# Graph edge aggregation, two-layer MLP, residual add and row normalization

A Trainium2 kernel in raw Bass, and a series of changes to it. Each change is traced through the code, then its result is given.

The tensor engine sums edge features with one-hot matmuls into `sum_ps`, the scalar engine copies each batch into `sums`, and a second matmul with `place` puts it into `turn_ps`. The vector engine adds that into a window of `agg_t`. Nodes are handled in 16 pieces, ten big ones and then `A`, `B`, `C_`, `ODD`, `E` and `END`: once a piece's groups are added, two matmul layers run, and the result is added to twice the prepared `x` rows and normalized per row. The vector engine's checks set `flag`, which selects a general path when the edge order does not fit the windows. The engines run the same batch loop side by side, and counted semaphores alone order them.

## The inputs

The reference program's inputs, by name, type and shape:

~~~text
x: float32 [6250, 128]
src: int32 [106250]
dst: int32 [106250]
edge_attr_128: float32 [106250, 128]
L0_gnn_u: float32 [64, 16]
L0_gnn_W1: float32 [272, 256]
L0_gnn_b1: float32 [256]
L0_gnn_W2: float32 [256, 128]
L0_gnn_b2: float32 [128]
~~~

## The kernel

This version passes the check below. Parts that the changes do not touch are left out, as marked.

~~~python
from contextlib import ExitStack
import concourse.bass as bass
from concourse import mybir
ALU = mybir.AluOpType
ACT = mybir.ActivationFunctionType
AX_X = mybir.AxisListType.X
F32 = mybir.dt.float32
I32 = mybir.dt.int32
P = 128
WIN = 32
R = 3
C = 4
ROWS = 128
TILES = C * R
SPAN = 112
EDGES_WIN = R * ROWS
EDGES_GRP = C * EDGES_WIN
SLOTS = 12
PAIR = 2
BUFFERS = 5
AHEAD = 5
IT = 6
BASE_PITCH = 8
BLOCK = 512
J = BLOCK // P
EPS = 1e-5
GEN_TILES = 10
COMPLETE_AT = [6, 12, 18, 24, 30, 36, 40, 46, 52, 58, 60, 64, 66, 67, 68]
SINGLE0 = 66
LATE_LOAD_AT = [2, 3, 4, 5, 7, 8]
LATE_TURN_STEP = [3, 5, 6]
LATE_SUM_STEP = [5, 6, 7]
def gnn_resnorm_kernel(nc: bass.Bass, x: bass.AP, dst: bass.AP, edges: bass.AP, u: bass.AP,
                       w1: bass.AP, b1: bass.AP, w2: bass.AP, b2: bass.AP, out: bass.AP):
    n_nodes, d = x.shape
    n_edges = edges.shape[0]
    d_glob = u.shape[1]
    hid = w1.shape[1]
    m_chunks = hid // P
    assert d == P and hid % P == 0 and w1.shape[0] == 2 * d + d_glob
    full_grp = n_edges // EDGES_GRP
    rest_edges = n_edges - full_grp * EDGES_GRP
# ... lines 43 to 61 left out
    A, B, C_, ODD, E, END = range(n_big, n_pieces)
    LAST = n_big - 1
    x_slot = [sum(p[2] for p in pieces[:n]) for n in range(n_pieces)]
    x_slots = sum(p[2] for p in pieces)
    complete_at = COMPLETE_AT + [n_grp]
    assert len(complete_at) == n_pieces
    least_at = [(complete_at[n], pieces[n + 1][0]) for n in range(n_pieces - 1)]
    batch_first = list(range(0, SINGLE0, PAIR)) + list(range(SINGLE0, n_grp)) + [n_grp]
    n_batch = len(batch_first) - 1
    def groups(b):
        return range(batch_first[b], batch_first[b + 1])
    hidden_step = [batch_first.index(c) for c in complete_at]
    out_step = [min(h + 1, n_batch) for h in hidden_step]
    y_step = out_step
    moments_step = [o + (n < LAST) for n, o in enumerate(out_step)]
    root_step = [m + 1 for m in moments_step]
    scale_step = root_step
    pool_scaled = range(LAST, E)
    assert all(a < b for a, b in zip(hidden_step, hidden_step[1:])) and hidden_step[END] == n_batch
    made_by = [min(b + 3 + sum(hidden_step[n] <= b for n in range(AHEAD - 2)), n_batch) for b in range(n_batch)]
    late_parts = [(A, B), (C_, ODD), (E, END)]
    turns = sorted([(1 if n == 0 else out_step[n - 1], (n,)) for n in range(n_big)]
                   + list(zip(LATE_TURN_STEP, late_parts)))
    x_order = [n for _, part in turns for n in part]
    turned_at = {part[0]: k for k, (_, part) in enumerate(turns)}
    x_load_at = {1: 0} | {complete_at[n - 1]: n for n in range(1, n_big)}
    hidden_x_step = [max(h - 1, turns[turned_at[n]][0] + 1) for n, h in enumerate(hidden_step[:n_big])]
    last_x_step = hidden_x_step[LAST]
# ... lines 90 to 96 left out
    with ExitStack() as ctx:
        def sb(name, shape, dt=F32):
            return ctx.enter_context(nc.sbuf_tensor(name, shape, dt))
        def psum(name, shape):
            return ctx.enter_context(nc.psum_tensor(name, shape, F32))
        def sem(name):
            return ctx.enter_context(nc.semaphore(name))
# ... lines 104 to 160 left out
        def rows(n, buffer):
            _, p, j = pieces[n]
            return buffer[0:p, x_slot[n]:x_slot[n] + j]
        def hidden_bank(n, m):
            _, p, j = pieces[n]
            if n < n_big:
                return hid_ps[m][:]
            bank, at = {A: (hid_ps[0], 0), B: (hid_ps[1], 0), C_: (keep_ps[0], 0), ODD: (xt_ps, 0),
                        E: (keep_ps[1], 0), END: ((xt_ps, 2 * P), (keep_ps[1], P))[m]}[n]
            return bank[:, at + m * p * j:at + (m + 1) * p * j]
        def late_cols(n):
            node0, p, j = pieces[n]
            return slice(node0 - late0, node0 - late0 + p * j)
        def part_cols(k):
            return slice(late_cols(late_parts[k][0]).start, late_cols(late_parts[k][-1]).stop)
        def hidden_out(n, m):
            _, p, j = pieces[n]
            to = hid_t[:, n % 2, m] if n < n_big else hid_t_late[:, (n - n_big) % 3, m, 0:p * j]
            return to
        def out_bank(n):
            return {B: hid_ps[0], ODD: hid_ps[0], E: hid_ps[1]}.get(n, out_ps)
        pad_set = sem("pad_set")
        dst_landed = sem("dst_landed")
        bases_landed = sem("bases_landed")
        weights_landed = sem("weights_landed")
        edges_landed = [sem(f"edges_landed{i}") for i in range(SLOTS)]
        x_landed = [sem(f"x_landed{k}") for k in range(len(turns))]
        consts_ready = sem("consts_ready")
        pool_step = sem("pool_step")
        agg_zeroed = sem("agg_zeroed")
        prep = sem("prep")
        local_made = sem("local_made")
        local_turned = sem("local_turned")
        local_t_ready = sem("local_t_ready")
        worst_ready = sem("worst_ready")
        worst_turned = sem("worst_turned")
        flag_ready = sem("flag_ready")
        bias_summed = sem("bias_summed")
        bias_ready = sem("bias_ready")
        half_b2_ready = sem("half_b2_ready")
        onehot_ready = sem("onehot_ready")
# ... lines 202 to 240 left out
        gen_out_summed = sem("gen_out_summed")
        gen_xb_ready = sem("gen_xb_ready")
        gen_y_ready = sem("gen_y_ready")
        gen_stats_ready = sem("gen_stats_ready")
        gen_moments_ready = sem("gen_moments_ready")
        gen_std_ready = sem("gen_std_ready")
        gen_rstd_ready = sem("gen_rstd_ready")
        gen_normalized = sem("gen_normalized")
        gen_stored = sem("gen_stored")
        PREP_BASE_F, PREP_EXTREME, PREP_VIOL, PREP_WORST_ROW = 2, 3, 4, 5
        rel_at, spread_at, worst_at = (slice(n * P, n * P + n_grp) for n in range(3))
        n_weights = 7
        turned_to = [xt_ps, hid_ps[0], hid_ps[1], keep_ps[0]]
        assert R * n_grp <= BLOCK and len(turned_to) == C
        WORST_STEP = out_step[1] - 2
        CHECK0 = WORST_STEP - 4
        assert out_step[0] < WORST_STEP and CHECK0 >= 0
        n_stores = 2 + (n_pieces - n_big) + 1
        block = ctx.enter_context(nc.Block())
        @block.sync
        def _(sp):
            dst_full = dst[0:full_grp * EDGES_GRP].rearrange("(g c e) -> g c e", c=C, e=EDGES_WIN)
            sp.dma_start(dst_rows[0:pad0], dst_full[0:pad0]).then_inc(dst_landed, 16)
            def load_group(g):
                slot = g % SLOTS
                if g >= SLOTS:
                    sp.wait_ge(group_summed, g - SLOTS + 1)
                if g < full_grp:
                    sp.dma_start(edge_ring[0:ROWS, slot].rearrange("p (c r) f -> p c (r f)", c=C),
                                 edges[g * EDGES_GRP:(g + 1) * EDGES_GRP, :]
                                 .rearrange("(c p r) f -> p c (r f)", c=C, p=ROWS)).then_inc(edges_landed[slot], 16)
                    return
                at = g * EDGES_GRP
# ... lines 274 to 287 left out
            def load_x(n):
                node0, p, j = pieces[n]
                sp.dma_start(rows(n, x_all).rearrange("p j f -> p (j f)"),
                             x[node0:node0 + p * j, :].rearrange("(p j) f -> p (j f)", j=j)
                             ).then_inc(x_landed[n], 16)
            def load_x_late(k):
                n = A + k
                landed = x_landed[n_big + min(k // 2, 2)]
                if n == ODD:
                    for r0, r1 in ((0, odd_cut), (odd_cut, odd_nodes)):
                        sp.dma_start(x_all[r0:r1, x_slot[n]], x[odd0 + r0:odd0 + r1, :]).then_inc(landed, 16)
                    return
                node0, p, j = pieces[n]
                sp.dma_start(rows(n, x_all).rearrange("p j f -> p (j f)"),
                             x[node0:node0 + p * j, :].rearrange("(p j) f -> p (j f)", j=j)).then_inc(landed, 16)
            load_group(0)
            sp.wait_ge(pad_set, 1)
            sp.dma_start(dst_rows[pad0:full_grp], dst_full[pad0:full_grp]).then_inc(dst_landed, 16)
            sp.dma_start(dst_rows[full_grp:n_grp].rearrange("g c e -> g (c e)")[:, 0:rest_edges],
                         dst[full_grp * EDGES_GRP:n_edges].rearrange("(o e) -> o e", o=1)).then_inc(dst_landed, 16)
# ... lines 308 to 313 left out
            def store(n0, n1):
                node0, p, j = pieces[n0]
                nodes = sum(pieces[n][1] * pieces[n][2] for n in range(n0, n1))
                src = x_all[0:p, x_slot[n0]:x_slot[n0] + (n1 - n0) * j].rearrange("p (n j) f -> p n (j f)", j=j)
                to = out[node0:node0 + nodes, :].rearrange("(n p j) f -> p n (j f)", p=p, j=j)
                cut = p if p == P else odd_cut
                sp.dma_start(to[0:cut], src[0:cut]).then_inc(stored, 16)
                if cut < p:
                    sp.dma_start(to[cut:p], src[cut:p]).then_inc(stored, 16)
            def wait_scaled(n):
                if n in pool_scaled:
                    sp.wait_ge(late_normalized, n - pool_scaled.start + 1)
                else:
                    sp.wait_ge(normalized, sum(m not in pool_scaled for m in range(n + 1)))
# ... lines 328 to 367 left out
        def _(pool):
# ... lines 369 to 372 left out
            nc.gpsimd.iota(iota[:], [[1, BLOCK]], base=0, channel_multiplier=0,
                           allow_small_or_imprecise_dtypes=True).then_inc(consts_ready, 1)
            nc.gpsimd.memset(ident[:], 0.0).then_inc(consts_ready, 1)
            pool.wait_ge(consts_ready, 2)
            nc.gpsimd.affine_select(out=ident[:], in_=ident[:], compare_op=ALU.not_equal, fill=1.0, base=0,
# ... lines 378 to 387 left out
            def add_half_b2(k):
                pool.wait_ge(x_turned, k + 1)
                for n in turns[k][1]:
                    _, p, j = pieces[n]
                    xn = rows(n, x_all)
                    nc.gpsimd.tensor_tensor(xn, xn, half_b2[0:p].unsqueeze(1).broadcast_to([p, j, d]),
                                            ALU.add).then_inc(xb_ready, 1)
            def scale_rows(n):
                _, p, j = pieces[n]
                pool.wait_ge(rstd_ready, n + 1)
                for slot in range(x_slot[n], x_slot[n] + j):
                    last = nc.gpsimd.tensor_scalar(x_all[0:p, slot], x_all[0:p, slot], mean_var[0:p, slot, 0:1],
                                                   rstd[0:p, slot:slot + 1], ALU.subtract, ALU.mult)
                last.then_inc(late_normalized, 1)
            for b in range(scale_step[END] + 1):
                for k, (turn_step, _) in enumerate(turns):
# ... lines 404 to 409 left out
        def _(act):
# ... lines 411 to 418 left out
                (b2_rows[:], b2.rearrange("(o f) -> o f", o=1).broadcast_to([P, d])),
            ]
            assert len(loads) == n_weights
            act.dma_start(base_row[0:1, 0:n_grp],
                          dst.rearrange("(o e) -> o e", o=1)[:, 0:n_edges:EDGES_GRP],
                          allow_slow_non_contiguous=True).then_inc(bases_landed, 16)
            for to, src in loads:
                act.dma_start(to, src, allow_slow_non_contiguous=True).then_inc(weights_landed, 16)
            lt = local_t[:].rearrange("p (g t) -> p t g", t=TILES)
            for c, ps in enumerate(turned_to):
                act.wait_ge(local_turned, c + 1)
                nc.scalar.copy(lt[0:ROWS, c * R:(c + 1) * R],
                               ps[0:ROWS, 0:R * n_grp].rearrange("p (r g) -> p r g", g=n_grp)).then_inc(local_t_ready, 1)
            def copy_batch(b):
                k = len(groups(b))
                act.wait_ge(group_summed, batch_first[b + 1])
                if b >= 2:
                    act.wait_ge(batch_turned, b - 1)
                w = C * WIN if b < n_batch - 1 else last_wins * WIN
                nc.scalar.copy(sums[0:w, b % 2, 0:k], sum_ps[0:w, 0:k * d].rearrange("s (k f) -> s k f", k=k)
                               ).then_inc(batch_copied, 1)
            def copy_x_t(k):
                part = turns[k][1]
                act.wait_ge(x_turned, k + 1)
                if 2 <= part[0] < n_big:
                    act.wait_ge(hidden_summed, m_chunks * (part[0] - 1))
                at = 0
                for n in part:
                    _, p, j = pieces[n]
                    to = x_t[:, n % 2] if n < n_big else x_t_late[:, late_cols(n)]
                    last = nc.scalar.copy(to.rearrange("f (p j) -> f j p", j=j),
                                          xt_ps[:, at:at + p * j].rearrange("f (j p) -> f j p", j=j))
                    at += p * j
                last.then_inc(x_t_ready, 1)
            def keep_chunk(m):
                act.wait_ge(late_x_summed, m + 1)
                nc.scalar.copy(x_hid_late[:, m], keep_ps[m][:, 0:2 * half]).then_inc(late_x_kept, 1)
            def relu(n):
                _, p, j = pieces[n]
                for m in range(m_chunks):
                    if n < n_big or n == END:
                        act.wait_ge(hidden_summed, m_chunks * n + m + 1)
                    elif n <= B:
                        act.wait_ge(late_added, m_chunks * (n - A) + m + 1)
                    else:
                        act.wait_ge(hidden_summed, m_chunks * (n + 1))
                    if m == 0 and (2 <= n < n_big or n >= n_big + 3):
                        act.wait_ge(out_summed, n - 1 if n < n_big else n - 2)
                    src = x_hid_late[:, m, late_cols(n)] if A <= n <= B else hidden_bank(n, m)
                    nc.scalar.activation(hidden_out(n, m).rearrange("h (j p) -> h j p", j=j),
                                         src.rearrange("h (p j) -> h j p", j=j), ACT.Relu,
                                         bias=bias[:, m:m + 1]).then_inc(hidden_ready, 1)
            def root(n):
                _, p, _ = pieces[n]
                act.wait_ge(moments_ready, n + 1)
                nc.scalar.activation(rows(n, std), rows(n, mean_var)[:, :, 1], ACT.Sqrt,
                                     bias=eps_col[0:p]).then_inc(std_ready, 1)
            for b in range(n_batch):
                copy_batch(b)
                if b == 0:
                    act.wait_ge(weights_landed, 16 * n_weights)
                    nc.scalar.mul(half_b2[:], b2_rows[:], 0.5).then_inc(half_b2_ready, 1)
                if b == 1:
                    act.wait_ge(bias_summed, 1)
                    for m in range(m_chunks):
                        last = nc.scalar.activation(bias[:, m:m + 1], out_ps[:, m:m + 1], ACT.Identity,
                                                    bias=b1_col[:, m:m + 1])
                    last.then_inc(bias_ready, 1)
                    act.wait_ge(bias_ready, 1)
                for n in range(LAST):
                    if root_step[n] == b:
                        root(n)
                for n in range(n_pieces):
                    if hidden_step[n] == b:
                        relu(n)
                for n in range(LAST, E):
                    if root_step[n] == b:
                        root(n)
                if LATE_SUM_STEP[0] == b:
                    for m in range(m_chunks):
                        keep_chunk(m)
                for k, (turn_step, _) in enumerate(turns):
                    if turn_step == b:
                        copy_x_t(k)
            relu(END)
            root(E)
            root(END)
            act.wait_ge(flag_ready, 1)
            general = act.value_load(flag[0:1, 0:1], min_val=0, max_val=1)
            with act.If(general > 0):
                act.wait_ge(gen_start, 1)
                def gen_piece(n, p):
                    act.wait_ge(gen_x_turned, n + 1)
                    nc.scalar.copy(x_t[:, 0, 0:p], xt_ps[:, 0:p]).then_inc(gen_x_t_ready, 1)
                    for m in range(m_chunks):
                        act.wait_ge(gen_hidden_summed, m_chunks * n + m + 1)
                        nc.scalar.activation(hid_t[:, 0, m, 0:p], hid_ps[m][:, 0:p], ACT.Relu,
                                             bias=bias[:, m:m + 1]).then_inc(gen_hidden_ready, 1)
                    act.wait_ge(gen_moments_ready, n + 1)
                    nc.scalar.activation(std[0:p, 0:1], mean_var[0:p, 0, 1:2], ACT.Sqrt,
                                         bias=eps_col[0:p]).then_inc(gen_std_ready, 1)
# ... lines 520 to 523 left out
        def _(dve):
# ... lines 525 to 530 left out
            for n, (g, least) in enumerate(least_at):
                last = nc.vector.tensor_scalar(late_base[:, n:n + 1], row_no[:], g - 0.5, float(least),
                                               ALU.is_gt, ALU.mult)
            last.then_inc(pad_set, 1)
            dve.wait_ge(pad_set, 3)
            nc.vector.tensor_reduce(least_base[:], late_base[:], AX_X, ALU.max).then_inc(pad_set, 1)
            dve.wait_ge(bases_landed, 16)
            nc.vector.tensor_scalar(bases[0:1, :].rearrange("o (k i) -> o k i", i=BASE_PITCH)[:, :, 0:IT],
                                    base_row[0:1, :].rearrange("o (k i) -> o k i", i=IT),
                                    float(n_nodes - 1), 0.0, ALU.min, ALU.max).then_inc(prep, 1)
            dve.wait_ge(dst_landed, 48)
            nc.vector.tensor_copy(base_f[0:n_grp], dst_rows[0:n_grp, :, 0]).then_inc(prep, 1)
            dve.wait_ge(prep, PREP_BASE_F)
            nc.vector.tensor_scalar(rel[0:n_grp], base_f[0:n_grp], base_f[0:n_grp, 0:1], None,
                                    ALU.subtract).then_inc(rel_ready, 1)
            for c in range(C):
                nc.vector.tensor_tensor(local_rows[0:n_grp, c], dst_rows[0:n_grp, c],
                                        base_f[0:n_grp, c:c + 1].broadcast_to([n_grp, EDGES_WIN]),
                                        ALU.subtract).then_inc(local_made, 1)
            dve.wait_ge(rel_turned, 1)
            nc.vector.tensor_scalar(rel_t[:, 0:n_grp], out_ps[0:C, rel_at], win_row[:], None,
                                    ALU.subtract).then_inc(rel_t_ready, 1)
            dve.wait_ge(rel_spread, 1)
            nc.vector.tensor_scalar(rel_cols[:], out_ps[:, spread_at], row_no[:], None,
                                    ALU.add).then_inc(rel_cols_ready, 1)
            dve.wait_ge(local_made, C)
            def make_onehot(b):
                g, k = batch_first[b], len(groups(b))
                if b >= BUFFERS:
                    dve.wait_ge(group_summed, batch_first[b - BUFFERS + 1])
                loc = local_t[0:ROWS, g * TILES:(g + k) * TILES].unsqueeze(2).broadcast_to([ROWS, k * TILES, WIN])
                cols = iota[0:ROWS, 0:WIN].unsqueeze(1).broadcast_to([ROWS, k * TILES, WIN])
                nc.vector.tensor_tensor(onehot[0:ROWS, b % BUFFERS, 0:k * TILES], cols, loc,
                                        ALU.is_equal).then_inc(onehot_ready, 1)
            def make_place(b):
                g, k = batch_first[b], len(groups(b))
                if b >= BUFFERS:
                    dve.wait_ge(batch_turned, b - BUFFERS + 1)
                if k == 1:
                    nc.vector.tensor_scalar(place[:, b % BUFFERS, 0], iota[:, 0:SPAN], rel_cols[:, g:g + 1], None,
                                            ALU.is_equal).then_inc(place_ready, 1)
                else:
                    cols = iota[:, 0:SPAN].unsqueeze(1).broadcast_to([P, k, SPAN])
                    at = rel_cols[:, g:g + k].unsqueeze(2).broadcast_to([P, k, SPAN])
                    nc.vector.tensor_tensor(place[:, b % BUFFERS, 0:k], cols, at, ALU.is_equal).then_inc(place_ready, 1)
            loaded = {}
            def load_bases(k):
                n = min(IT, n_grp - k * IT)
                _, vals = nc.values_load_multi_w_load_instructions(
                    bases[0:1, k * BASE_PITCH:k * BASE_PITCH + n], engines=[mybir.EngineType.DVE],
                    min_val=0, max_val=n_nodes - 1,
                    skip_runtime_bounds_check_because="bases were clamped to the nodes on the chip")
                return vals
            def add_batch(b):
                for i, g in enumerate(groups(b)):
                    if g % IT == 0:
                        loaded["bases"] = load_bases(g // IT)
                    if i == 0:
                        dve.wait_ge(batch_turned, b + 1)
                    if g > 0:
                        dve.wait_ge(group_added, g)
                    to = agg_t[:, bass.ds(loaded["bases"][g % IT], SPAN)]
                    nc.vector.tensor_tensor(to, to, turn_ps[:, i * SPAN:(i + 1) * SPAN],
                                            ALU.add).then_inc(group_added, 1)
            def norm_step(n, step):
                _, p, j = pieces[n]
                y_n, stats_n, moments_n = rows(n, x_all), rows(n, stats), rows(n, mean_var)
                std_n, rstd_n = rows(n, std), rows(n, rstd)
                if step == 0:
                    dve.wait_ge(out_summed, n + 1)
                    dve.wait_ge(xb_ready, x_order.index(n) + 1)
                    y_flat = y_n.rearrange("p j f -> p (j f)")
                    nc.vector.scalar_tensor_tensor(
                        out=y_flat, in0=y_flat, scalar=2.0, in1=out_bank(n)[0:p, 0:j * d],
                        op0=ALU.mult, op1=ALU.add).then_inc(y_ready, 1)
                elif step == 1:
                    dve.wait_ge(y_ready, n + 1)
                    for jj in range(j):
                        last = nc.vector.bn_stats(stats_n[:, jj], y_n[:, jj])
                    last.then_inc(stats_ready, 1)
                elif step == 2:
                    dve.wait_ge(stats_ready, n + 1)
                    for jj in range(j):
                        last = nc.vector.bn_aggr(moments_n[:, jj], stats_n[:, jj])
                    last.then_inc(moments_ready, 1)
                elif step == 3:
                    dve.wait_ge(std_ready, n + 1)
                    nc.vector.reciprocal(rstd_n, std_n).then_inc(rstd_ready, 1)
                elif step == 4:
                    dve.wait_ge(rstd_ready, n + 1)
                    for jj in range(j):
                        last = nc.vector.tensor_scalar(y_n[:, jj], y_n[:, jj], moments_n[:, jj, 0:1],
                                                       rstd_n[:, jj:jj + 1], ALU.subtract, ALU.mult)
                    last.then_inc(normalized, 1)
            def add_x_hidden(n):
                dve.wait_ge(hidden_summed, m_chunks * (n + 1))
                if n == A:
                    dve.wait_ge(late_x_kept, m_chunks)
                for m in range(m_chunks):
                    xh = x_hid_late[:, m, late_cols(n)]
                    nc.vector.tensor_tensor(xh, hidden_bank(n, m), xh, ALU.add).then_inc(late_added, 1)
            def check(step):
                if step == 0:
                    nc.vector.tensor_reduce(extreme[0:n_grp, 0], local_rows[0:n_grp], AX_X, ALU.max)
                elif step == 1:
                    nc.vector.tensor_reduce(extreme[0:n_grp, 1], local_rows[0:n_grp], AX_X, ALU.min).then_inc(prep, 1)
                elif step == 2:
                    dve.wait_ge(prep, PREP_EXTREME)
                    dve.wait_ge(pad_set, 4)
                    nc.vector.tensor_scalar(viol[0:n_grp, 0], extreme[0:n_grp, 0], float(WIN - 1), None, ALU.subtract)
                    nc.vector.tensor_scalar(viol[0:n_grp, 1], extreme[0:n_grp, 1], -1.0, None, ALU.mult)
                    nc.vector.tensor_scalar(viol[0:n_grp, 2], base_f[0:n_grp], -1.0, least_base[0:n_grp],
                                            ALU.mult, ALU.add)
                    nc.vector.tensor_scalar(viol[0:n_grp, 3], base_f[0:n_grp], float(n_nodes - 1), None,
                                            ALU.subtract)
                    nc.vector.tensor_scalar(viol[0:n_grp, 4], rel[0:n_grp], float(SPAN - WIN), None, ALU.subtract)
                    nc.vector.tensor_scalar(viol[0:n_grp, 5], rel[0:n_grp], -1.0, None, ALU.mult).then_inc(prep, 1)
                    dve.wait_ge(prep, PREP_VIOL)
                    nc.vector.tensor_reduce(worst[0:n_grp], viol[0:n_grp].rearrange("g v c -> g (v c)"), AX_X,
                                            ALU.max).then_inc(worst_ready, 1)
                elif step == 3:
                    dve.wait_ge(worst_turned, 1)
                    nc.vector.tensor_reduce(worst_row[0:1], out_ps[0:1, worst_at], AX_X,
                                            ALU.max).then_inc(prep, 1)
                    dve.wait_ge(prep, PREP_WORST_ROW)
                    nc.vector.tensor_scalar(flag[0:1], worst_row[0:1], 0.0, None, ALU.is_gt).then_inc(flag_ready, 1)
            dve.wait_ge(local_t_ready, C)
            make_onehot(0)
            dve.wait_ge(rel_cols_ready, 1)
            make_place(0)
            make_onehot(1)
            dve.wait_ge(agg_zeroed, 1)
            for b in range(n_batch):
                if b == WORST_STEP + 1:
                    check(3)
                for n in (A, B):
                    if hidden_step[n] == b:
                        add_x_hidden(n)
                add_batch(b)
                for m in range(made_by[b - 1] if b > 0 else 2, made_by[b]):
                    make_onehot(m)
                    make_place(m - 1)
                if b == n_batch - AHEAD - 1:
                    make_place(n_batch - 1)
                if CHECK0 <= b < CHECK0 + 3:
                    check(b - CHECK0)
                for n in range(END):
                    if y_step[n] == b:
                        norm_step(n, 0)
                    if moments_step[n] == b:
                        norm_step(n, 1)
                        norm_step(n, 2)
                    if scale_step[n] == b:
                        norm_step(n, 3)
                        if n not in pool_scaled:
                            norm_step(n, 4)
            norm_step(E, 3)
            norm_step(E, 4)
            for step in range(5):
                norm_step(END, step)
            general = dve.value_load(flag[0:1, 0:1], min_val=0, max_val=1)
            with dve.If(general > 0):
                dve.wait_ge(gen_start, 1)
                nc.vector.memset(agg_t[:], 0.0).then_inc(gen_zeroed, 1)
                dve.wait_ge(gen_zeroed, 1)
                def gen_match(tiles, tile_rows, t0, rel_count, tiles_before, adds_before):
                    for t in range(tiles):
                        dve.wait_ge(gen_tile_used, tiles_before + t - 1)
                        nc.vector.tensor_scalar(gen_onehot[0:tile_rows, t % 2], iota[0:tile_rows],
                                                gen_rel[0:tile_rows, t0 + t:t0 + t + 1], None,
                                                ALU.is_equal).then_inc(gen_onehot_ready, 1)
                    dve.wait_ge(gen_tile_used, tiles_before + tiles)
                    nc.vector.tensor_scalar(gen_rel[0:tile_rows, t0:t0 + tiles], gen_rel[0:tile_rows, t0:t0 + tiles],
                                            -float(BLOCK), None, ALU.add).then_inc(gen_rel_ready, 1)
                    dve.wait_ge(gen_rel_ready, rel_count)
                    dve.wait_ge(gen_added, adds_before)
                def gen_add(nb):
                    at = agg_t[:, bass.ds(nb * BLOCK, BLOCK)]
                    nc.vector.tensor_tensor(at, at, sum_ps[:, :], ALU.add).then_inc(gen_added, 1)
# ... lines 710 to 713 left out
                for nb in range(gen_blocks):
# ... lines 715 to 718 left out
                    nc.vector.tensor_scalar(gen_rel[0:gen_rest, GEN_TILES:], gen_rel[0:gen_rest, GEN_TILES:],
                                            -float(BLOCK), None, ALU.add).then_inc(gen_rel_ready, 1)
                    dve.wait_ge(gen_rel_ready, nb + 2)
                    gen_add(nb)
# ... lines 723 to 731 left out
                def gen_piece(n, p, loads):
# ... lines 733 to 748 left out
                    nc.vector.tensor_scalar(y_n, y_n, mean_var[0:p, 0, 0:1], rstd[0:p, 0:1],
                                            ALU.subtract, ALU.mult).then_inc(gen_normalized, 1)
                with dve.Fori(0, gen_x) as n:
                    gen_piece(n, P, 1)
                gen_piece(gen_x, gen_odd, 2)
        @block.tensor
        def _(pe):
            pe.wait_ge(consts_ready, 4)
            pe.wait_ge(rel_ready, 1)
            nc.tensor.transpose(out_ps[0:C, rel_at], rel[0:n_grp, :], ident[0:n_grp, 0:n_grp]).then_inc(rel_turned, 1)
            for c in range(C):
                pe.wait_ge(local_made, c + 1)
                for r in range(R):
                    last = nc.tensor.transpose(turned_to[c][0:ROWS, r * n_grp:(r + 1) * n_grp],
                                               local_rows[0:n_grp, c, r::R], ident[0:n_grp, 0:n_grp])
                last.then_inc(local_turned, 1)
            pe.wait_ge(rel_t_ready, 1)
            nc.tensor.matmul(out_ps[:, spread_at], to_window[:], rel_t[:, 0:n_grp], start=True,
                             stop=True).then_inc(rel_spread, 1)
            def sum_group(b, i, g):
                slot, bank = g % SLOTS, sum_ps[:, i * d:(i + 1) * d]
                pe.wait_ge(edges_landed[slot], 16 * (g // SLOTS + (1 if g < full_grp else rest_wins + 3)))
                for r in range(R):
                    for c in range(C if g < full_grp else last_wins):
                        whole = g < full_grp or c < rest_wins
                        p = ROWS if whole else rest_rows + (r < rest_tiles)
                        last = nc.tensor.matmul(bank[c * WIN:(c + 1) * WIN],
                                                onehot[0:p, b % BUFFERS, i * TILES + c * R + r],
                                                edge_ring[0:p, slot, c * R + r],
                                                start=(r == 0), stop=(r == R - 1))
                last.then_inc(group_summed, 1)
            def sum_batch(b):
                pe.wait_ge(onehot_ready, b + 1)
                for i, g in enumerate(groups(b)):
                    sum_group(b, i, g)
            def turn_batch(b):
                pe.wait_ge(batch_copied, b + 1)
                pe.wait_ge(place_ready, b + 1)
                if b > 0:
                    pe.wait_ge(group_added, batch_first[b])
                w = C * WIN if b < n_batch - 1 else last_wins * WIN
                for i in range(len(groups(b))):
                    last = nc.tensor.matmul(turn_ps[:, i * SPAN:(i + 1) * SPAN], sums[0:w, b % 2, i],
                                            place[0:w, b % BUFFERS, i], start=True, stop=True)
                last.then_inc(batch_turned, 1)
            def turn_x(k):
                part = turns[k][1]
                if part[0] < n_big:
                    pe.wait_ge(x_landed[part[0]], 16)
                else:
                    of = late_parts.index(part)
                    pe.wait_ge(x_landed[n_big + of], 48 if ODD in part else 32)
                if k > 0:
                    pe.wait_ge(x_t_ready, k)
                at = 0
                for n in part:
                    _, p, j = pieces[n]
                    for jj in range(j):
                        last = nc.tensor.transpose(xt_ps[:, at:at + p], x_all[0:p, x_slot[n] + jj], ident[0:p, 0:p])
                        at += p
                last.then_inc(x_turned, 1)
            def sum_x_kept():
                pe.wait_ge(x_t_ready, turned_at[A] + 1)
                for m in range(m_chunks):
                    nc.tensor.matmul(keep_ps[m][:, 0:2 * half], w1_x[:, m * P:(m + 1) * P], x_t_late[:, part_cols(0)],
                                     start=True, stop=True).then_inc(late_x_summed, 1)
            def sum_x_late(n, m, clear):
                nc.tensor.matmul(hidden_bank(n, m), w1_x[:, m * P:(m + 1) * P], x_t_late[:, late_cols(n)],
                                 start=clear, stop=False, skip_group_check=True)
            def sum_hidden_x(n):
                pe.wait_ge(x_t_ready, turned_at[n] + 1)
                if n > 0:
                    pe.wait_ge(hidden_ready, m_chunks * n)
                for m in range(m_chunks):
                    nc.tensor.matmul(hidden_bank(n, m), w1_x[:, m * P:(m + 1) * P], x_t[:, n % 2],
                                     start=True, stop=False)
            def sum_hidden_a(n):
                node0, p, j = pieces[n]
                pe.wait_ge(group_added, complete_at[n])
                if A <= n <= B:
                    pe.wait_ge(hidden_ready, m_chunks * n_big)
                for m in range(m_chunks):
                    if n == END:
                        pe.wait_ge(hidden_ready, m_chunks * (ODD + m + 1))
                    nc.tensor.matmul(hidden_bank(n, m), w1_a[:, m * P:(m + 1) * P], agg_t[:, node0:node0 + p * j],
                                     start=A <= n <= B, stop=True, skip_group_check=n > B).then_inc(hidden_summed, 1)
            def sum_out(n):
                _, p, j = pieces[n]
                if 0 < n <= A:
                    pe.wait_ge(y_ready, n)
                elif n in (B, E):
                    pe.wait_ge(late_added, m_chunks * (1 if n == B else 2))
                elif n > A:
                    pe.wait_ge(y_ready, {C_: A, ODD: B, END: C_}[n] + 1)
                if n == 1:
                    pe.wait_ge(flag_ready, 1)
                pe.wait_ge(hidden_ready, m_chunks * (n + 1))
                for jj in range(j):
                    for m in range(m_chunks):
                        last = nc.tensor.matmul(out_bank(n)[0:p, jj * d:(jj + 1) * d],
                                                hidden_out(n, m)[:, jj * p:(jj + 1) * p],
                                                w2_sb[:, m], start=(m == 0), stop=(m == m_chunks - 1))
                last.then_inc(out_summed, 1)
            pe.wait_ge(local_t_ready, C)
            for b in range(n_batch):
                sum_batch(b)
                for n in range(n_pieces):
                    if n < n_big and hidden_x_step[n] == b:
                        sum_hidden_x(n)
                    if hidden_step[n] == b:
                        sum_hidden_a(n)
                for n in range(END):
                    if out_step[n] == b and n not in range(B, E):
                        sum_out(n)
                turn_batch(b)
                for n in range(B, E):
                    if out_step[n] == b:
                        sum_out(n)
                if b == 1:
                    pe.wait_ge(weights_landed, 16 * n_weights)
                    for m in range(m_chunks):
                        last = nc.tensor.matmul(out_ps[:, m:m + 1], w1_u[:, m * P:(m + 1) * P], u_col[:],
                                                start=True, stop=True)
                    last.then_inc(bias_summed, 1)
                if b == WORST_STEP:
                    pe.wait_ge(worst_ready, 1)
                    pe.wait_ge(y_ready, 1)
                    nc.tensor.transpose(out_ps[0:1, worst_at], worst[0:n_grp, 0:1],
                                        ident[0:n_grp, 0:n_grp]).then_inc(worst_turned, 1)
                for k, (turn_step, _) in enumerate(turns):
                    if turn_step == b:
# ... lines 880 to 890 left out
                    sum_x_late(E, 0, True)
                    sum_x_late(E, 1, False)
                    sum_x_late(END, 1, False)
                if b == last_x_step:
                    pe.wait_ge(x_t_ready, len(turns))
                    sum_x_late(ODD, 0, True)
                    sum_x_late(ODD, 1, False)
                    sum_x_late(END, 0, False)
            sum_hidden_a(END)
            sum_out(END)
            pe.wait_ge(flag_ready, 1)
            general = pe.value_load(flag[0:1, 0:1], min_val=0, max_val=1)
            with pe.If(general > 0):
                pe.wait_ge(gen_start, 1)
                flat = edge_ring[:].rearrange("p s r f -> p (s r) f")
                nbs = gen_blocks
                pe.wait_ge(gen_zeroed, 1)
                pe.wait_ge(gen_landed, 32)
                for nb in range(nbs):
# ... lines 910 to 924 left out
                def gen_piece(n, p, loads):
                    pe.wait_ge(gen_x_landed, 16 * n + 16 * loads)
                    nc.tensor.transpose(xt_ps[:, 0:p], x_all[0:p, 0], ident[0:p, 0:p]).then_inc(gen_x_turned, 1)
                    pe.wait_ge(gen_x_t_ready, n + 1)
                    for m in range(m_chunks):
# ... lines 930 to 934 left out
                    for m in range(m_chunks):
                        last = nc.tensor.matmul(out_ps[0:p, 0:d], hid_t[:, 0, m, 0:p], w2_sb[:, m],
                                                start=(m == 0), stop=(m == m_chunks - 1))
                    last.then_inc(gen_out_summed, 1)
                with pe.Fori(0, gen_x) as n:
                    gen_piece(n, P, 1)
                gen_piece(gen_x, gen_odd, 2)
_INS = ["x", "dst", "edge_attr_128", "L0_gnn_u", "L0_gnn_W1", "L0_gnn_b1", "L0_gnn_W2", "L0_gnn_b2"]
def kernel(**inputs):
# ... lines 944 to 949 left out
    for name in _INS:
        a = _np.ascontiguousarray(inputs[name])
        arrays[f"in_{name}_dram"] = a
        args.append(nc.dram_tensor(f"in_{name}_dram", a.shape, _mybir.dt.from_np(a.dtype), kind="ExternalInput").ap())
    shape = _np.shape(inputs["x"])
    args.append(nc.dram_tensor("out_0_dram", shape, _mybir.dt.float32, kind="ExternalOutput").ap())
# ... lines 956 to 959 left out
~~~

## The check

Each version is built for the chip and then run in the instruction-level simulator with its race detector on. The run must end, and the outputs must be finite and agree with the reference within bounds. A version can fail by a data race (a PSUM bank conflict among them), a semaphore race, a deadlock, NaN or inf, wrong values, a read of memory that it has not written, or a refusal by the build. The simulator fills memory that was never written with NaN and refuses most reads of bytes that still belong to an earlier tile.

## Change 1, to the kernel above

~~~diff
--- before.py
+++ after.py
@@ -12,7 +12,7 @@
 C = 4
 ROWS = 128
 TILES = C * R
-SPAN = 112
+SPAN = P
 EDGES_WIN = R * ROWS
 EDGES_GRP = C * EDGES_WIN
 SLOTS = 12
@@ -189,7 +189,6 @@
         pool_step = sem("pool_step")
         agg_zeroed = sem("agg_zeroed")
         prep = sem("prep")
-        local_made = sem("local_made")
         local_turned = sem("local_turned")
         local_t_ready = sem("local_t_ready")
         worst_ready = sem("worst_ready")
@@ -247,11 +246,12 @@
         gen_rstd_ready = sem("gen_rstd_ready")
         gen_normalized = sem("gen_normalized")
         gen_stored = sem("gen_stored")
-        PREP_BASE_F, PREP_EXTREME, PREP_VIOL, PREP_WORST_ROW = 2, 3, 4, 5
+        PREP_BASE_F, PREP_LOCAL, PREP_EXTREME, PREP_VIOL, PREP_WORST_ROW = 2, 3, 4, 5, 6
         rel_at, spread_at, worst_at = (slice(n * P, n * P + n_grp) for n in range(3))
         n_weights = 7
-        turned_to = [xt_ps, hid_ps[0], hid_ps[1], keep_ps[0]]
-        assert R * n_grp <= BLOCK and len(turned_to) == C
+        per_bank = BLOCK // n_grp
+        turned_to = [xt_ps, hid_ps[0]]
+        assert per_bank * len(turned_to) >= TILES
         WORST_STEP = out_step[1] - 2
         CHECK0 = WORST_STEP - 4
         assert out_step[0] < WORST_STEP and CHECK0 >= 0
@@ -425,10 +425,14 @@
             for to, src in loads:
                 act.dma_start(to, src, allow_slow_non_contiguous=True).then_inc(weights_landed, 16)
             lt = local_t[:].rearrange("p (g t) -> p t g", t=TILES)
-            for c, ps in enumerate(turned_to):
-                act.wait_ge(local_turned, c + 1)
-                nc.scalar.copy(lt[0:ROWS, c * R:(c + 1) * R],
-                               ps[0:ROWS, 0:R * n_grp].rearrange("p (r g) -> p r g", g=n_grp)).then_inc(local_t_ready, 1)
+            t0 = 0
+            for n, ps in enumerate(turned_to):
+                act.wait_ge(local_turned, n + 1)
+                t1 = min(t0 + per_bank, TILES)
+                last = nc.scalar.copy(lt[0:ROWS, t0:t1],
+                                      ps[0:ROWS, 0:(t1 - t0) * n_grp].rearrange("p (t g) -> p t g", g=n_grp))
+                t0 = t1
+            last.then_inc(local_t_ready, 1)
             def copy_batch(b):
                 k = len(groups(b))
                 act.wait_ge(group_summed, batch_first[b + 1])
@@ -543,17 +547,16 @@
             dve.wait_ge(prep, PREP_BASE_F)
             nc.vector.tensor_scalar(rel[0:n_grp], base_f[0:n_grp], base_f[0:n_grp, 0:1], None,
                                     ALU.subtract).then_inc(rel_ready, 1)
-            for c in range(C):
-                nc.vector.tensor_tensor(local_rows[0:n_grp, c], dst_rows[0:n_grp, c],
-                                        base_f[0:n_grp, c:c + 1].broadcast_to([n_grp, EDGES_WIN]),
-                                        ALU.subtract).then_inc(local_made, 1)
+            nc.vector.tensor_tensor(local_rows[0:n_grp], dst_rows[0:n_grp],
+                                    base_f[0:n_grp].unsqueeze(2).broadcast_to([n_grp, C, EDGES_WIN]),
+                                    ALU.subtract).then_inc(prep, 1)
             dve.wait_ge(rel_turned, 1)
             nc.vector.tensor_scalar(rel_t[:, 0:n_grp], out_ps[0:C, rel_at], win_row[:], None,
                                     ALU.subtract).then_inc(rel_t_ready, 1)
             dve.wait_ge(rel_spread, 1)
             nc.vector.tensor_scalar(rel_cols[:], out_ps[:, spread_at], row_no[:], None,
                                     ALU.add).then_inc(rel_cols_ready, 1)
-            dve.wait_ge(local_made, C)
+            dve.wait_ge(prep, PREP_LOCAL)
             def make_onehot(b):
                 g, k = batch_first[b], len(groups(b))
                 if b >= BUFFERS:
@@ -654,7 +657,7 @@
                                             ALU.max).then_inc(prep, 1)
                     dve.wait_ge(prep, PREP_WORST_ROW)
                     nc.vector.tensor_scalar(flag[0:1], worst_row[0:1], 0.0, None, ALU.is_gt).then_inc(flag_ready, 1)
-            dve.wait_ge(local_t_ready, C)
+            dve.wait_ge(local_t_ready, 1)
             make_onehot(0)
             dve.wait_ge(rel_cols_ready, 1)
             make_place(0)
@@ -756,15 +759,17 @@
             pe.wait_ge(consts_ready, 4)
             pe.wait_ge(rel_ready, 1)
             nc.tensor.transpose(out_ps[0:C, rel_at], rel[0:n_grp, :], ident[0:n_grp, 0:n_grp]).then_inc(rel_turned, 1)
-            for c in range(C):
-                pe.wait_ge(local_made, c + 1)
-                for r in range(R):
-                    last = nc.tensor.transpose(turned_to[c][0:ROWS, r * n_grp:(r + 1) * n_grp],
-                                               local_rows[0:n_grp, c, r::R], ident[0:n_grp, 0:n_grp])
-                last.then_inc(local_turned, 1)
             pe.wait_ge(rel_t_ready, 1)
             nc.tensor.matmul(out_ps[:, spread_at], to_window[:], rel_t[:, 0:n_grp], start=True,
                              stop=True).then_inc(rel_spread, 1)
+            pe.wait_ge(prep, PREP_LOCAL)
+            for t in range(TILES):
+                c, r = divmod(t, R)
+                ps, col = turned_to[t // per_bank], t % per_bank
+                last = nc.tensor.transpose(ps[0:ROWS, col * n_grp:(col + 1) * n_grp], local_rows[0:n_grp, c, r::R],
+                                           ident[0:n_grp, 0:n_grp])
+                if col == per_bank - 1 or t == TILES - 1:
+                    last.then_inc(local_turned, 1)
             def sum_group(b, i, g):
                 slot, bank = g % SLOTS, sum_ps[:, i * d:(i + 1) * d]
                 pe.wait_ge(edges_landed[slot], 16 * (g // SLOTS + (1 if g < full_grp else rest_wins + 3)))
@@ -849,7 +854,7 @@
                                                 hidden_out(n, m)[:, jj * p:(jj + 1) * p],
                                                 w2_sb[:, m], start=(m == 0), stop=(m == m_chunks - 1))
                 last.then_inc(out_summed, 1)
-            pe.wait_ge(local_t_ready, C)
+            pe.wait_ge(local_t_ready, 1)
             for b in range(n_batch):
                 sum_batch(b)
                 for n in range(n_pieces):
~~~

The change widens `SPAN` from 112 to `P`, subtracts all of `local_rows` in one instruction counted on `prep`, packs the transposes into two banks and signals `local_t_ready` once. Two things are to be checked: whether the copies into `local_t` take every tile from the columns of `turned_to` where its transpose put it, and whether each wait on `prep` names the count its producer reaches.

The assert `per_bank * len(turned_to) >= TILES` needs `per_bank` of at least 6, and `complete_at` rises past 68 to `n_grp`, so `BLOCK // n_grp` is at most 7. Tile `t = c * R + r` goes to bank `t // per_bank`, block `t % per_bank`. With 7, `xt_ps` holds tiles 0 to 6 and `hid_ps[0]` tiles 7 to 11. The copies take seven blocks into `lt[0:ROWS, 0:7]` at `local_turned` 1 and five into `lt[0:ROWS, 7:12]` at 2; with 6 they split six and six. The PSUM page of the Trainium skill gives matmuls completion in program order and ScalarE a strict FIFO, so the increment on the second copy covers both. Both engines wait for 1. The printed uses of `SPAN` all take the one constant, and two groups then fill columns 0 to 255 of `turn_ps`.

The vector engine raises `prep` for `bases`, `base_f`, `local_rows`, the second `extreme` reduction, `viol` and `worst_row`: counts 1 to 6. The waits name 2 before `rel`, 3 before the transposes and 4, 5, 6 in `check`, each its own producer's count. The `rel` transpose and spread matmul precede the wait for 3, so no circle forms.

Verdict: it passes the check.

Result: the version passed the check.

## Change 2, to the kernel above

~~~diff
--- before.py
+++ after.py
@@ -849,7 +849,7 @@
                                                 hidden_out(n, m)[:, jj * p:(jj + 1) * p],
                                                 w2_sb[:, m], start=(m == 0), stop=(m == m_chunks - 1))
                 last.then_inc(out_summed, 1)
-            pe.wait_ge(local_t_ready, C)
+            pe.wait_ge(local_t_ready, 1)
             for b in range(n_batch):
                 sum_batch(b)
                 for n in range(n_pieces):
~~~

The change lowers the count of `local_t_ready` for which the tensor engine waits before its batch loop from `C` to 1. Two things are to be checked: whether all four banks of `turned_to` have been copied out before the tensor engine writes `xt_ps`, `hid_ps` or `keep_ps` again, and whether `onehot_ready` reaches 1 only after all of `local_t` that `make_onehot(0)` reads is written.

The scalar engine raises `local_t_ready` once behind each of its four copies. The tensor engine's batch loop opens with `sum_batch(0)`, which first executes `pe.wait_ge(onehot_ready, b + 1)` with `b` at 0 and then writes `sum_ps`. The later writers of `xt_ps`, `hid_ps` and `keep_ps`, such as `turn_x`, `sum_hidden_x` and `sum_hidden_a`, are issued further down that loop. `onehot_ready` reaches 1 through `make_onehot(0)`, and the vector engine issues that behind `dve.wait_ge(local_t_ready, C)`, which still asks for 4. All four banks are therefore copied out before any of them is written again.

`make_onehot(0)` takes `g = 0` and `k = 2`, so it reads 24 columns of `local_t`: tiles 0 to 11 of two groups. Copy `c` writes tiles `c * R` to `c * R + 2` for every group, and four copies make 12 tiles. The count 4 consists of exactly those four completions, and the increment of `onehot_ready` hangs on the comparison itself.

The copies need only `local_turned`, raised ahead of the tensor engine's wait, so nothing can block.

Verdict: it passes the check.

Result: the version passed the check.

## Change 3, to the kernel above

~~~diff
--- before.py
+++ after.py
@@ -30,6 +30,8 @@
 LATE_LOAD_AT = [2, 3, 4, 5, 7, 8]
 LATE_TURN_STEP = [3, 5, 6]
 LATE_SUM_STEP = [5, 6, 7]
+LATE_OUT_STEP = [31, 33, 34, 36, 36, 37]
+BEFORE_TURN = (0, 3)
 def gnn_resnorm_kernel(nc: bass.Bass, x: bass.AP, dst: bass.AP, edges: bass.AP, u: bass.AP,
                        w1: bass.AP, b1: bass.AP, w2: bass.AP, b2: bass.AP, out: bass.AP):
     n_nodes, d = x.shape
@@ -71,12 +73,15 @@
     def groups(b):
         return range(batch_first[b], batch_first[b + 1])
     hidden_step = [batch_first.index(c) for c in complete_at]
-    out_step = [min(h + 1, n_batch) for h in hidden_step]
+    out_step = [h + 1 for h in hidden_step[:n_big]] + LATE_OUT_STEP
+    before_turn = list(range(n_big)) + [A + n for n in BEFORE_TURN]
+    assert all(h < o for h, o in zip(hidden_step[:END], out_step)) and out_step[END] == n_batch
     y_step = out_step
     moments_step = [o + (n < LAST) for n, o in enumerate(out_step)]
     root_step = [m + 1 for m in moments_step]
     scale_step = root_step
     pool_scaled = range(LAST, E)
+    last_roots = [n for n in range(END) if root_step[n] == n_batch]
     assert all(a < b for a, b in zip(hidden_step, hidden_step[1:])) and hidden_step[END] == n_batch
     made_by = [min(b + 3 + sum(hidden_step[n] <= b for n in range(AHEAD - 2)), n_batch) for b in range(n_batch)]
     late_parts = [(A, B), (C_, ODD), (E, END)]
@@ -491,7 +496,7 @@
                 for n in range(n_pieces):
                     if hidden_step[n] == b:
                         relu(n)
-                for n in range(LAST, E):
+                for n in range(LAST, END):
                     if root_step[n] == b:
                         root(n)
                 if LATE_SUM_STEP[0] == b:
@@ -501,7 +506,8 @@
                     if turn_step == b:
                         copy_x_t(k)
             relu(END)
-            root(E)
+            for n in last_roots:
+                root(n)
             root(END)
             act.wait_ge(flag_ready, 1)
             general = act.value_load(flag[0:1, 0:1], min_val=0, max_val=1)
@@ -667,6 +673,9 @@
                     if hidden_step[n] == b:
                         add_x_hidden(n)
                 add_batch(b)
+                for n in range(END):
+                    if y_step[n] == b:
+                        norm_step(n, 0)
                 for m in range(made_by[b - 1] if b > 0 else 2, made_by[b]):
                     make_onehot(m)
                     make_place(m - 1)
@@ -675,8 +684,6 @@
                 if CHECK0 <= b < CHECK0 + 3:
                     check(b - CHECK0)
                 for n in range(END):
-                    if y_step[n] == b:
-                        norm_step(n, 0)
                     if moments_step[n] == b:
                         norm_step(n, 1)
                         norm_step(n, 2)
@@ -684,8 +691,10 @@
                         norm_step(n, 3)
                         if n not in pool_scaled:
                             norm_step(n, 4)
-            norm_step(E, 3)
-            norm_step(E, 4)
+            for n in last_roots:
+                norm_step(n, 3)
+                if n not in pool_scaled:
+                    norm_step(n, 4)
             for step in range(5):
                 norm_step(END, step)
             general = dve.value_load(flag[0:1, 0:1], min_val=0, max_val=1)
@@ -857,12 +866,12 @@
                         sum_hidden_x(n)
                     if hidden_step[n] == b:
                         sum_hidden_a(n)
-                for n in range(END):
-                    if out_step[n] == b and n not in range(B, E):
+                for n in before_turn:
+                    if out_step[n] == b:
                         sum_out(n)
                 turn_batch(b)
-                for n in range(B, E):
-                    if out_step[n] == b:
+                for n in range(A, END):
+                    if out_step[n] == b and n not in before_turn:
                         sum_out(n)
                 if b == 1:
                     pe.wait_ge(weights_landed, 16 * n_weights)
~~~

The change takes the late pieces' output steps from `LATE_OUT_STEP`, orders `sum_out` by `before_turn`, moves `norm_step(n, 0)` directly behind `add_batch`, and finishes the pieces in `last_roots` after the loops. Two things are to be checked: whether `out_summed` rises in the piece order that its waiters assume, and whether `std_ready` and `rstd_ready` are each raised once per piece, in order, through `ODD`, `E` and `END`.

The assert `out_step[END] == n_batch` makes `n_batch` 37. `before_turn` holds pieces 0 to 10 and 13. Pieces 0 to 9 have steps 4 to 30, `A` 31, `B` 33, `C_` 34; at step 36 `ODD` is issued before `turn_batch(36)` and `E` after it, and `END` follows the loop. `out_summed` thus rises in order 0 to 15, as `norm_step(n, 0)` and `relu` count it. The earlier `norm_step(n, 0)` still stands behind `add_batch(b)`, and `made_by[b - 1]` is at least `b + 2` or all 37, so `place` for batch `b` exists before the vector engine waits. At step 36 `sum_out(ODD)` needs `y_ready` 12, given by `B` at step 33.

`root_step` gives 6 to 29 for pieces 0 to 8 and 31, 32, 34, 35 for pieces 9 to 12: 13 increments of `std_ready` in the loop. `ODD` and `E` have 37, which no `b` equals, so both sit in `last_roots`; they raise it to 14 and 15, and `root(END)` to 16. `scale_step` is the same list, so `norm_step(n, 3)` raises `rstd_ready` once per piece in that same order.

Verdict: it passes the check.

Result: the version passed the check.

## Change 4, on top of change 3

~~~diff
--- before.py
+++ after.py
@@ -506,8 +506,7 @@
                     if turn_step == b:
                         copy_x_t(k)
             relu(END)
-            for n in last_roots:
-                root(n)
+            root(E)
             root(END)
             act.wait_ge(flag_ready, 1)
             general = act.value_load(flag[0:1, 0:1], min_val=0, max_val=1)
~~~

The change replaces the scalar engine's closing loop over `last_roots` with a single call `root(E)` ahead of `root(END)`. Two things are to be checked: whether every piece's rows of `std` are written before `norm_step(n, 3)` reads them, and whether `std_ready` reaches the count for which `norm_step(END, 3)` waits.

`LATE_OUT_STEP` gives `ODD` (13) and `E` (14) step 36, so both have `root_step` 37, which equals `n_batch`. The scalar engine's loops call `root` only for a `b` up to 36, hence for pieces 0 to 12, and leave `std_ready` at 13. After `relu(END)` only `root(E)` and `root(END)` follow, so `root(ODD)`, which writes `rows(ODD, std)`, is never issued. `x_slot` gives every piece its own columns, so `root(E)` does not fill those of `ODD`.

The vector engine still loops over `last_roots`, and `norm_step(ODD, 3)` comes first. It waits for `std_ready` at `n + 1`, that is 14. `root(E)` makes the 14th increment, so the wait passes on the wrong piece's signal, and `reciprocal` reads the `std` columns of `ODD`, which were not written.

The count is a second fault: `root(E)` brings `std_ready` only to 14, while `norm_step(E, 3)` waits for 15, and `root(END)` needs the `moments_ready` that the vector engine raises only behind that wait. That wait stands behind the reciprocal of `ODD` on the vector engine, so the unwritten read is met first.

Verdict: it reads memory that it has not written, or goes out of bounds.

Result: the version read memory that it had not written, or went out of bounds.

~~~text
RuntimeError: Attempt to read data for sbuf tensor std (id: 49) accessed memory that's uninitialized
~~~

## Change 5, on top of change 1

~~~diff
--- before.py
+++ after.py
@@ -189,6 +189,7 @@
         pool_step = sem("pool_step")
         agg_zeroed = sem("agg_zeroed")
         prep = sem("prep")
+        local_made = sem("local_made")
         local_turned = sem("local_turned")
         local_t_ready = sem("local_t_ready")
         worst_ready = sem("worst_ready")
@@ -252,7 +253,7 @@
         per_bank = BLOCK // n_grp
         turned_to = [xt_ps, hid_ps[0]]
         assert per_bank * len(turned_to) >= TILES
-        WORST_STEP = out_step[1] - 2
+        WORST_STEP = out_step[1] - 1
         CHECK0 = WORST_STEP - 4
         assert out_step[0] < WORST_STEP and CHECK0 >= 0
         n_stores = 2 + (n_pieces - n_big) + 1
~~~

The change declares a semaphore `local_made` that nothing uses and sets `WORST_STEP` to `out_step[1] - 1`, which moves the steps of `check` and the transpose of `worst` one batch later. Two things are to be checked: whether `check(3)` can raise `flag_ready` without needing anything the tensor engine issues after `sum_out(1)`, and whether the `worst_at` columns of `out_ps` stay untouched until `check(3)` has read them.

`out_step[1]` is 7, so `WORST_STEP` becomes 6 and `CHECK0` 2. The checks run at batches 2, 3 and 4, and `worst_ready` rises at batch 4. The tensor engine transposes `worst` at the end of batch 6, behind `turn_batch(6)`. In batch 7 it reaches `sum_out(1)` before `turn_batch(7)` and waits for `flag_ready`. On the vector engine `check(3)` opens batch 7, ahead of `add_batch(7)`, which is what needs `turn_batch(7)`. It waits only for `worst_turned` and its own `prep`. Its way through batch 6 needs `turn_batch(6)` and, for `norm_step(0, 3)`, `root(0)`, whose `moments_ready` came at batch 5. Nothing behind `sum_out(1)` is required.

`worst_at` covers columns from 256 of `out_ps`, which piece 0's output also uses. The transpose waits for `y_ready` at 1, raised by `norm_step(0, 0)` at batch 4 after reading that output. The next writer of `out_ps` is `sum_out(1)`. Its `flag_ready` comes from an instruction behind `dve.wait_ge(prep, PREP_WORST_ROW)`, the count that the reduction over `worst_at` raises on completion. The unused `local_made` orders nothing.

Verdict: it passes the check.

Result: the version passed the check.

## Change 6, on top of change 3

~~~diff
--- before.py
+++ after.py
@@ -691,10 +691,8 @@
                         norm_step(n, 3)
                         if n not in pool_scaled:
                             norm_step(n, 4)
-            for n in last_roots:
-                norm_step(n, 3)
-                if n not in pool_scaled:
-                    norm_step(n, 4)
+            norm_step(E, 3)
+            norm_step(E, 4)
             for step in range(5):
                 norm_step(END, step)
             general = dve.value_load(flag[0:1, 0:1], min_val=0, max_val=1)
~~~

The change replaces the vector engine's closing loop over `last_roots` with `norm_step(E, 3)` and `norm_step(E, 4)`. Two things are to be checked: whether `rstd_ready` reaches the count for which `norm_step(E, 4)` waits, and whether the rows of `rstd` that `scale_rows` reads for each piece in `pool_scaled` are written before its wait is satisfied.

`last_roots` holds `ODD` (13) and `E` (14), both with `scale_step` 37, equal to `n_batch`. The vector engine's loop therefore runs `norm_step(n, 3)` for pieces 0 to 12 and leaves `rstd_ready` at 13. After the loop `norm_step(E, 3)` finds `std_ready` at 15, since the scalar engine still roots both pieces, and raises `rstd_ready` to 14. `norm_step(E, 4)` waits for `n + 1`, that is 15. The next reciprocal is that of `END`, behind this wait on the same engine, so the vector engine blocks itself here.

`pool_scaled` is `range(LAST, E)`, pieces 9 to 13, so `ODD` is scaled on GpSimd. `scale_rows(ODD)` waits for `rstd_ready` at 14. The reciprocal of `ODD` was to be that 14th increment; now the reciprocal of `E` is. It writes the columns at `x_slot[E]`, while `scale_rows(ODD)` reads `rstd[0:p, slot:slot + 1]` at `x_slot[ODD]`.

GpSimd is released by the same increment that leaves the vector engine one short. It keeps running while that engine is parked, so it reads the unwritten `rstd` column before the whole machine is at rest.

Verdict: it reads memory that it has not written, or goes out of bounds.

Result: the version read memory that it had not written, or went out of bounds.

~~~text
RuntimeError: Attempt to read data for sbuf tensor rstd (id: 50) accessed memory that's uninitialized
~~~

## Change 7, on top of change 1

~~~diff
--- before.py
+++ after.py
@@ -12,7 +12,7 @@
 C = 4
 ROWS = 128
 TILES = C * R
-SPAN = P
+SPAN = 112
 EDGES_WIN = R * ROWS
 EDGES_GRP = C * EDGES_WIN
 SLOTS = 12
@@ -425,14 +425,10 @@
             for to, src in loads:
                 act.dma_start(to, src, allow_slow_non_contiguous=True).then_inc(weights_landed, 16)
             lt = local_t[:].rearrange("p (g t) -> p t g", t=TILES)
-            t0 = 0
-            for n, ps in enumerate(turned_to):
-                act.wait_ge(local_turned, n + 1)
-                t1 = min(t0 + per_bank, TILES)
-                last = nc.scalar.copy(lt[0:ROWS, t0:t1],
-                                      ps[0:ROWS, 0:(t1 - t0) * n_grp].rearrange("p (t g) -> p t g", g=n_grp))
-                t0 = t1
-            last.then_inc(local_t_ready, 1)
+            for c, ps in enumerate(turned_to):
+                act.wait_ge(local_turned, c + 1)
+                nc.scalar.copy(lt[0:ROWS, c * R:(c + 1) * R],
+                               ps[0:ROWS, 0:R * n_grp].rearrange("p (r g) -> p r g", g=n_grp)).then_inc(local_t_ready, 1)
             def copy_batch(b):
                 k = len(groups(b))
                 act.wait_ge(group_summed, batch_first[b + 1])
~~~

The change sets `SPAN` to 112 and makes the scalar engine copy `R` tiles from each bank of `turned_to` into `local_t`, raising `local_t_ready` after each copy. Two things are to be checked: whether the copies write all `TILES` tiles of `local_t` from the columns where the transposes put them, and whether `local_t_ready` at 1 means that everything `make_onehot` reads is written.

`turned_to` has two banks, and the tensor engine still puts tile `t` into bank `t // per_bank`. `per_bank` is 6 or 7, because the assert needs at least 6 and `n_grp` exceeds 68. The scalar engine's loop now runs twice and copies `R`, three, tiles each time. For `c = 0` it fills tiles 0 to 2 from the first three blocks of `xt_ps`. For `c = 1` it fills tiles 3 to 5 from the first three blocks of `hid_ps[0]`, which hold tiles from `per_bank` on, so these values are wrong. Tiles 6 to 11 get no copy.

`local_t_ready` rises after each copy, to 2 in all, and the vector engine waits for 1. `make_onehot(0)` can thus start with only tiles 0 to 2 written, unordered against the second copy. It reads `local_t[0:ROWS, 0:24]`, tiles 0 to 11 of groups 0 and 1. Even if the second copy has landed, 12 of those 24 columns were never written.

The early count meets the same instruction, but tiles 6 to 11 are missing in either order. The misplaced tiles 3 to 5 would show only in the sums, later. The first one-hot comparison reads unwritten `local_t`.

Verdict: it reads memory that it has not written, or goes out of bounds.

Result: the version read memory that it had not written, or went out of bounds.

~~~text
RuntimeError: Attempt to read data for sbuf tensor local_t (id: 12) accessed memory that's partially uninitialized
~~~
